# A change to a kernel

A Trainium2 kernel in Tile for eight cores. Each change is traced through the code before it is run; then its result is given, and at the end why.

## The inputs

From the reference program:

~~~python
kernel_name = 'mk_conv_attn_hybrid_d2_conv_nchw128_f0c822'
~~~

The reference program's inputs, by name, type and shape, before any split over the cores:

~~~text
x: bfloat16 [8, 128, 48, 48]
L0_conv_Wq: bfloat16 [128, 128]
L0_conv_bq: bfloat16 [128]
L0_conv_Wk: bfloat16 [128, 128]
L0_conv_bk: bfloat16 [128]
L0_conv_Wv: bfloat16 [128, 128]
L0_conv_bv: bfloat16 [128]
L0_conv_se_w1: bfloat16 [8, 128]
L0_conv_se_w2: bfloat16 [128, 8]
L0_conv_gamma: bfloat16 [1]
L1_ffn_router_w: bfloat16 [128, 8]
L1_ffn_router_b: bfloat16 [8]
L1_ffn_expert_w: bfloat16 [8, 128, 128]
L1_ffn_expert_b: bfloat16 [8, 128]
~~~

## The kernel

This version passes the check below.

~~~python
import heapq
from contextlib import ExitStack
from concourse import mybir, bass, masks
F32 = mybir.dt.float32
BF = mybir.dt.bfloat16
U32 = mybir.dt.uint32
ALU = mybir.AluOpType
ACT = mybir.ActivationFunctionType
N = 2304
C = 128
NB = N // 128
E = 8
L1_CHUNKS = [3] * 6
L2_CHUNKS = [3, 3, 3, 3, 3, 2, 1]
MAXB = 3
LOOKAHEAD = 2
def input_shard_spec():
    return {"x": (("core_a", "core_b", "hbm"), None, None, None)}
def spans(sizes):
    res, s = [], 0
    for n in sizes:
        res.append((s, n))
        s += n
    return res
def kernel(tc, ins, outs):
    nc = tc.nc
    out = outs[0]
    with ExitStack() as st:
        const = st.enter_context(tc.sbuf_pool(name="const", bufs=1))
        small = st.enter_context(tc.sbuf_pool(name="small", bufs=4))
        work = st.enter_context(tc.sbuf_pool(name="work", bufs=3))
        ppool = st.enter_context(tc.sbuf_pool(name="pp", bufs=8))
        ps_s = st.enter_context(tc.psum_pool(name="ps_s", bufs=3))
        ps_av = st.enter_context(tc.psum_pool(name="ps_av", bufs=2))
        ps_m = st.enter_context(tc.psum_pool(name="ps_m", bufs=3))
        def misc(shape, dt=F32):
            return ps_m.tile(shape, dt, name="misc", tag="misc")
        def load(name, shape, src, eng=None, dt=BF):
            tl = const.tile(shape, dt, name=name)
            (eng or nc.sync).dma_start(out=tl[:], in_=src)
            return tl
        x_sb = const.tile([C, N], BF, name="x_sb")
        xv = ins["x"].rearrange("b c h w -> (b c) (h w)")
        for k in range(6):
            nc.sync.dma_start(out=x_sb[:, k * 384:(k + 1) * 384], in_=xv[:, k * 384:(k + 1) * 384])
        warm = const.tile([C, 1], F32, name="warm")
        nc.vector.memset(warm[:], 0.0)
        nc.scalar.activation(warm[:], warm[:], ACT.Exp)
        blank = const.tile([C, 512], BF, name="blank")
        nc.vector.memset(blank[:], 0.0)
        def keep_warm(n, cols):
            wp = misc([C, 512])
            for _ in range(n):
                nc.tensor.matmul(wp[:, 0:cols], lhsT=blank[:, 0:128], rhs=blank[:, 0:cols], start=True, stop=True)
        wq = load("wq", [C, C], ins["L0_conv_Wq"][:, :])
        wk = load("wk", [C, C], ins["L0_conv_Wk"][:, :])
        bq = load("bq", [C, 1], ins["L0_conv_bq"][:].unsqueeze(1))
        wv = load("wv", [C, C], ins["L0_conv_Wv"][:, :])
        gam = load("gam", [C, 1], ins["L0_conv_gamma"][:].unsqueeze(0).to_broadcast([C, 1]))
        bv = load("bv", [C, 1], ins["L0_conv_bv"][:].unsqueeze(1))
        w1 = load("w1", [8, C], ins["L0_conv_se_w1"][:, :])
        w2 = load("w2", [C, 8], ins["L0_conv_se_w2"][:, :])
        rw = load("rw", [C, E], ins["L1_ffn_router_w"][:, :])
        rb = load("rb", [C, E], ins["L1_ffn_router_b"][:].unsqueeze(0).to_broadcast([C, E]))
        we = load("we", [C, E, C], ins["L1_ffn_expert_w"][:, :, :].rearrange("e d c -> d e c"))
        eb = load("eb", [E, C], ins["L1_ffn_expert_b"][:, :])
        gmat = const.tile([C, C], F32, name="gmat")
        nc.gpsimd.memset(gmat[:], 1.0 / 6.0)
        g3 = gmat[:].rearrange("p (q r) -> p q r", r=4)
        nc.gpsimd.affine_select(out=g3, in_=g3, pattern=[[-4, 32], [0, 4]], compare_op=ALU.is_ge, fill=0.0,
                                base=0, channel_multiplier=1)
        nc.gpsimd.affine_select(out=g3, in_=g3, pattern=[[4, 32], [0, 4]], compare_op=ALU.is_ge, fill=0.0,
                                base=3, channel_multiplier=-1)
        gmat2 = const.tile([C, C], F32, name="gmat2")
        nc.gpsimd.tensor_scalar(gmat2[:], gmat[:], 1.0 / 1536.0, None, op0=ALU.mult)
        epsc = const.tile([C, 3], F32, name="epsc")
        nc.gpsimd.memset(epsc[:], 0.0)
        nc.gpsimd.memset(epsc[:, 1:2], 1.5e-5)
        mhalf = const.tile([C, MAXB], F32, name="mhalf")
        nc.gpsimd.memset(mhalf[:], -0.5)
        ident = const.tile([C, C], BF, name="ident")
        masks.make_identity(nc, ident[:])
        identf = const.tile([C, C], F32, name="identf")
        nc.gpsimd.tensor_copy(identf[:], ident[:])
        iota8 = const.tile([C, E], U32, name="iota8")
        nc.gpsimd.iota(iota8[:], pattern=[[1, E]], base=0, channel_multiplier=0)
        v = const.tile([C, NB, 130], BF, name="v")
        nc.gpsimd.memset(v[:, :, 128:129], 1.0)
        s = const.tile([C, NB, 130], BF, name="s")
        nc.gpsimd.memset(s[:, :, 128:129], 1.0)
        stats = const.tile([C, 4, 6], F32, name="stats")
        for q, k in enumerate((0, 1, 4, 5)):
            nc.vector.bn_stats(stats[:, q, :], x_sb[:, k * 384:(k + 1) * 384])
        asum = const.tile([C, 2, 3], F32, name="asum")
        scrap = const.tile([C, 4, 384], BF, name="scrap")
        for q, k in enumerate((2, 3)):
            xs = x_sb[:, k * 384:(k + 1) * 384]
            nc.scalar.activation(scrap[:, 2 * q, :], xs, ACT.Identity, accum_out=asum[:, q, 0:1])
            nc.scalar.activation(scrap[:, 2 * q + 1, :], xs, ACT.Square, accum_out=asum[:, q, 1:2])
            nc.vector.tensor_scalar_mul(asum[:, q, 2:3], asum[:, q, 0:1], -1.0)
        mv = const.tile([C, 3], F32, name="mv")
        nc.vector.bn_aggr(mv[:, 0:2], stats[:].rearrange("p a b -> p (a b)"))
        nc.vector.scalar_tensor_tensor(mv[:, 1:2], mv[:, 0:1], mv[:, 0:1], mv[:, 1:2], op0=ALU.mult, op1=ALU.add)
        nc.vector.tensor_scalar_mul(mv[:, 2:3], mv[:, 0:1], -1.0)
        gps = misc([C, 3])
        def group_stats():
            nc.tensor.matmul(gps[:], lhsT=gmat[:], rhs=epsc[:], start=True, stop=False)
            for q in range(2):
                nc.tensor.matmul(gps[:], lhsT=gmat2[:], rhs=asum[:, q, :], start=False, stop=False)
            nc.tensor.matmul(gps[:], lhsT=gmat[:], rhs=mv[:], start=False, stop=True)
        aps = misc([C, C])
        at = const.tile([C, C], BF, name="at")
        ab = const.tile([C, 1], F32, name="ab")
        wvt = const.tile([C, C], BF, name="wvt")
        gst = const.tile([C, 3], F32, name="gst")
        ve = const.tile([C, 1], F32, name="ve")
        rstd = const.tile([C, 1], F32, name="rstd")
        xn = const.tile([C, N], BF, name="xn")
        def xn_chunk(k):
            sl = slice(k * 384, (k + 1) * 384)
            nc.vector.tensor_scalar(xn[:, sl], x_sb[:, sl], gst[:, 0:1], rstd[:, 0:1],
                                    op0=ALU.subtract, op1=ALU.mult)
        def fold_weights():
            nc.tensor.matmul(aps[:], lhsT=wq[:], rhs=wk[:], start=True, stop=True)
            nc.scalar.copy(at[:], aps[:])
            abps = misc([C, 1])
            nc.tensor.matmul(abps[:], lhsT=wk[:], rhs=bq[:], start=True, stop=True)
            nc.scalar.copy(ab[:], abps[:])
        def fold_values():
            wvps = misc([C, C], BF)
            nc.tensor.transpose(wvps[:], wv[:], ident[:])
            nc.vector.tensor_scalar_mul(wvt[:], wvps[:], gam[:, 0:1])
        g = const.tile([C, N], BF, name="g")
        def g_chunk(k):
            sl = slice(k * 384, (k + 1) * 384)
            gp = misc([C, 384])
            nc.tensor.matmul(gp[:], lhsT=at[:], rhs=xn[:, sl], start=True, stop=True)
            if k == 0:
                nc.scalar.activation(g[:, sl], gp[:], ACT.Identity, bias=ab[:, 0:1])
            else:
                nc.vector.tensor_scalar_add(g[:, sl], gp[:], ab[:, 0:1])
        def v_chunk(k):
            vp = misc([C, 3, C])
            for b in range(3):
                j = k * 3 + b
                nc.tensor.matmul(vp[:, b, :], lhsT=xn[:, j * 128:(j + 1) * 128], rhs=wvt[:], start=True, stop=True)
            nc.vector.tensor_copy(v[:, k * 3:(k + 1) * 3, 0:128], vp[:])
        xr = const.tile([C, N], F32, name="xr")
        xrt = const.tile([C, NB, C], F32, name="xrt")
        w1t = const.tile([C, 8], F32, name="w1t")
        w2t = const.tile([8, C], F32, name="w2t")
        ym = const.tile([C, 1], F32, name="ym")
        h1 = const.tile([8, 1], F32, name="h1")
        yr = const.tile([C, 1], F32, name="yr")
        alpha = const.tile([C, 1], F32, name="alpha")
        beta = const.tile([C, 1], F32, name="beta")
        def se_weights():
            w1ps = misc([C, 8], BF)
            nc.tensor.transpose(w1ps[:], w1[:], ident[0:8, 0:8])
            nc.vector.tensor_copy(w1t[:], w1ps[:])
            w2ps = misc([8, C], BF)
            nc.tensor.transpose(w2ps[:], w2[:], ident[:])
            nc.vector.tensor_copy(w2t[:], w2ps[:])
            nc.vector.tensor_add(ym[:], asum[:, 0, 0:1], asum[:, 1, 0:1])
            nc.vector.tensor_scalar(ym[:], ym[:], 1.0 / 2304.0, gst[:, 0:1], op0=ALU.mult, op1=ALU.subtract)
            nc.vector.scalar_tensor_tensor(ym[:], mv[:, 0:1], 2.0 / 3.0, ym[:], op0=ALU.mult, op1=ALU.add)
            nc.vector.tensor_mul(ym[:], ym[:], rstd[:])
        def se_hidden():
            h1p = misc([8, 1])
            nc.tensor.matmul(h1p[:], lhsT=w1t[:], rhs=ym[:], start=True, stop=True)
            nc.vector.tensor_scalar_max(h1[:], h1p[:], 0.0)
        def se_gate():
            h2p = misc([C, 1])
            nc.tensor.matmul(h2p[:], lhsT=w2t[:], rhs=h1[:], start=True, stop=True)
            ysig = const.tile([C, 1], F32, name="ysig")
            nc.scalar.activation(ysig[:], h2p[:], ACT.Tanh, scale=0.5)
            nc.vector.tensor_scalar(ysig[:], ysig[:], 0.5, 0.5, op0=ALU.mult, op1=ALU.add)
            nc.vector.tensor_mul(yr[:], ysig[:], rstd[:])
            nc.vector.tensor_scalar_add(alpha[:], yr[:], 1.0)
            gbv = const.tile([C, 1], F32, name="gbv")
            nc.vector.tensor_mul(gbv[:], gam[:], bv[:])
            nc.vector.scalar_tensor_tensor(beta[:], yr[:], gst[:, 2:3], gbv[:], op0=ALU.mult, op1=ALU.add)
            for k in range(6):
                sl = slice(k * 384, (k + 1) * 384)
                nc.gpsimd.tensor_scalar(xr[:, sl], x_sb[:, sl], alpha[:, 0:1], beta[:, 0:1],
                                        op0=ALU.mult, op1=ALU.add)
        def xr_chunk(k):
            xp = misc([C, 3, C])
            for b in range(3):
                j = k * 3 + b
                nc.tensor.transpose(xp[:, b, :], xr[:, j * 128:(j + 1) * 128], identf[:])
            nc.vector.tensor_copy(xrt[:, k * 3:(k + 1) * 3, :], xp[:])
        def norm_rows(src, b0, nb):
            mvb = small.tile([C, MAXB, 2], F32, name="mvb", tag="mvb")
            for b in range(nb):
                s6 = small.tile([C, 6], F32, name="s6", tag="s6")
                nc.vector.bn_stats(s6[:], src[:, b0 + b, :])
                nc.vector.bn_aggr(mvb[:, b, :], s6[:])
            ve_ = small.tile([C, MAXB], F32, name="ve_", tag="ve_")
            nc.vector.tensor_scalar_add(ve_[:, 0:nb], mvb[:, 0:nb, 1], 1e-5)
            rs = small.tile([C, MAXB], F32, name="rs", tag="rs")
            nc.gpsimd.tensor_tensor(rs[:, 0:nb], ve_[:, 0:nb], mhalf[:, 0:nb], op=ALU.pow)
            return mvb, rs
        t = const.tile([C, NB, C], F32, name="t")
        sT = const.tile([C, N], BF, name="sT")
        t2 = const.tile([C, NB, C], F32, name="t2")
        every = const.tile([C, 8, N], BF, name="every")
        rlall = const.tile([C, NB], F32, name="rlall")
        varall = const.tile([C, NB], F32, name="varall")
        ones = const.tile([C, 1], BF, name="ones")
        nc.gpsimd.memset(ones[:], 1.0)
        seen = const.tile([1, 8], F32, name="seen")
        mine = const.tile([1, 1], F32, name="mine")
        def pick_experts(hT, gates, nb):
            lp = misc([C, MAXB, E])
            for b in range(nb):
                nc.tensor.matmul(lp[:, b, :], lhsT=hT[:, b * 128:(b + 1) * 128], rhs=rw[:], start=True, stop=True)
            lg = small.tile([C, MAXB, E], F32, name="lg", tag="lg")
            nc.vector.tensor_add(lg[:, 0:nb], lp[:, 0:nb], rb[:].unsqueeze(1).to_broadcast([C, nb, E]))
            top = small.tile([C, MAXB, 8], F32, name="top", tag="top")
            idx = small.tile([C, MAXB, 8], U32, name="idx", tag="idx")
            for b in range(nb):
                nc.vector.max(top[:, b, :], lg[:, b, :])
            dd = small.tile([C, MAXB], F32, name="dd", tag="dd")
            nc.vector.tensor_sub(dd[:, 0:nb], top[:, 0:nb, 0], top[:, 0:nb, 1])
            th = small.tile([C, MAXB], F32, name="th", tag="th")
            nc.scalar.activation(th[:, 0:nb], dd[:, 0:nb], ACT.Tanh, scale=0.5)
            for b in range(nb):
                nc.vector.max_index(idx[:, b, :], top[:, b, :], lg[:, b, :])
            eq = small.tile([C, 2, MAXB, E], F32, name="eq", tag="eq")
            for r in range(2):
                nc.vector.tensor_tensor(eq[:, r, 0:nb], iota8[:].unsqueeze(1).to_broadcast([C, nb, E]),
                                        idx[:, 0:nb, r:r + 1].to_broadcast([C, nb, E]), op=ALU.is_equal)
            g2 = small.tile([C, 2, MAXB], F32, name="g2", tag="g2")
            nc.vector.tensor_scalar(g2[:, 0, 0:nb], th[:, 0:nb], 0.5, 0.5, op0=ALU.mult, op1=ALU.add)
            nc.vector.tensor_scalar(g2[:, 1, 0:nb], th[:, 0:nb], -0.5, 0.5, op0=ALU.mult, op1=ALU.add)
            nc.vector.tensor_mul(eq[:, :, 0:nb], eq[:, :, 0:nb],
                                 g2[:, :, 0:nb].unsqueeze(3).to_broadcast([C, 2, nb, E]))
            nc.vector.tensor_add(gates[:, 0:nb], eq[:, 0, 0:nb], eq[:, 1, 0:nb])
        def gather_to_out(cc, recv, part, sl):
            inc = cc.remote_dma_broadcast_einops(every[:, :, sl], part, remote_sem=recv, repeat="R p f -> S p R f")
            cc.wait_inc(recv, inc, acquire=[every[:, :, sl]])
            nc.sync.dma_start(out=out.rearrange("r c h w -> c r (h w)")[:, :, sl], in_=every[:, :, sl])
        def guard_count():
            ok = const.tile([C, NB], F32, name="ok")
            okb = const.tile([C, NB], BF, name="okb")
            nc.vector.tensor_scalar(ok[:], rlall[:], 1e-25, None, op0=ALU.is_ge)
            nc.vector.scalar_tensor_tensor(ok[:], rlall[:], 1e25, ok[:], op0=ALU.is_le, op1=ALU.mult)
            nc.vector.scalar_tensor_tensor(okb[:], varall[:], 2e-5, ok[:], op0=ALU.is_ge, op1=ALU.mult)
            fl = misc([1, NB])
            nc.tensor.matmul(fl[:], lhsT=ones[:], rhs=okb[:], start=True, stop=True)
            nc.vector.reduce_sum(mine[:], fl[:], axis=mybir.AxisListType.X)
        def guard_share():
            recv = cc.sems[len(L2_CHUNKS)]
            inc = cc.remote_dma_broadcast_einops(seen[:].unsqueeze(2), mine[:], remote_sem=recv,
                                                 repeat="R p f -> S p R f")
            cc.wait_inc(recv, inc, acquire=[seen[:]])
        def guard_flag():
            tot = const.tile([1, 1], F32, name="tot")
            nc.vector.reduce_sum(tot[:], seen[:], axis=mybir.AxisListType.X)
            bad = const.tile([1, 1], mybir.dt.int32, name="bad")
            nc.vector.tensor_scalar(bad[:], tot[:], 8.0 * N - 0.5, None, op0=ALU.is_lt)
            state["bad"] = bad
        def recompute():
            def attend(ib, queries, keys, vals):
                row, prow = xr, x_sb
                for k in range(6):
                    sp = ps_s.tile([C, 384], F32, name="sp", tag="sp")
                    nc.tensor.matmul(sp[:], lhsT=queries[:, bass.ds(ib * 128, 128)], rhs=keys[:, k * 384:(k + 1) * 384],
                                     start=True, stop=True)
                    nc.vector.tensor_copy(row[:, k * 384:(k + 1) * 384], sp[:])
                neg = small.tile([C, 1], F32, name="neg", tag="neg")
                nc.vector.reduce_max(neg[:], row[:], axis=mybir.AxisListType.X)
                nc.vector.tensor_scalar_mul(neg[:], neg[:], -1.0)
                nc.scalar.activation(prow[:], row[:], ACT.Exp, bias=neg[:, 0:1])
                av = ps_av.tile([C, MAXB, 129], F32, name="av", tag="av")
                for k in range(6):
                    tp = misc([C, 384], BF)
                    for b in range(3):
                        j = k * 3 + b
                        nc.tensor.transpose(tp[:, b * 128:(b + 1) * 128], prow[:, j * 128:(j + 1) * 128], ident[:])
                    pt = ppool.tile([C, 384], BF, name="p", tag="p")
                    nc.vector.tensor_copy(pt[:], tp[:])
                    for b in range(3):
                        j = k * 3 + b
                        nc.tensor.matmul(av[:, 0, :], lhsT=pt[:, b * 128:(b + 1) * 128], rhs=vals[:, j, 0:129],
                                         start=(j == 0), stop=(j == NB - 1))
                rl = small.tile([C, MAXB], F32, name="rl", tag="rl")
                nc.vector.reciprocal(rl[:, 0:1], av[:, 0, 128:129])
                return av, rl
            def normed_transpose(src, dst, dst_t):
                mvb, rs = norm_rows(src, 0, 1)
                nc.vector.tensor_scalar(dst, src[:, 0, :], mvb[:, 0, 0:1], rs[:, 0:1], op0=ALU.subtract, op1=ALU.mult)
                tp = misc([C, 384], BF)
                nc.tensor.transpose(tp[:, 0:128], dst, ident[:])
                nc.vector.tensor_copy(dst_t, tp[:, 0:128])
            tb = const.tile([C, 1, C], F32, name="tb")
            sb = const.tile([C, C], BF, name="sb")
            with tc.For_i(0, NB) as ib:
                av, rl = attend(ib, g, xn, v)
                nc.vector.scalar_tensor_tensor(tb[:, 0, :], av[:, 0, 0:128], rl[:, 0:1],
                                               xrt[:, bass.ds(ib, 1), :].rearrange("p a c -> p (a c)"),
                                               op0=ALU.mult, op1=ALU.add)
                nc.vector.tensor_copy(t[:, bass.ds(ib, 1), :], tb[:])
                normed_transpose(tb, sb[:], sT[:, bass.ds(ib * 128, 128)])
                nc.vector.tensor_copy(s[:, bass.ds(ib, 1), 0:128], sb[:].unsqueeze(1))
            with tc.For_i(0, NB) as ib:
                av, rl = attend(ib, sT, sT, s)
                nc.vector.scalar_tensor_tensor(tb[:, 0, :], av[:, 0, 0:128], rl[:, 0:1],
                                               t[:, bass.ds(ib, 1), :].rearrange("p a c -> p (a c)"),
                                               op0=ALU.mult, op1=ALU.add)
                hT = work.tile([C, 384], BF, name="hT", tag="hT")
                normed_transpose(tb, sb[:], hT[:, 0:128])
                gates = small.tile([C, MAXB, E], BF, name="gates", tag="gates")
                pick_experts(hT, gates, 1)
                gtp = misc([E, 384], BF)
                nc.tensor.transpose(gtp[:, 0:128], gates[:, 0, :], ident[:])
                gT = work.tile([E, 384], BF, name="gT", tag="gT")
                nc.scalar.copy(gT[:, 0:128], gtp[:, 0:128])
                yw = work.tile([C, E, C], BF, name="yw", tag="yw")
                zb = work.tile([C, MAXB, C], BF, name="z", tag="z")
                nc.vector.tensor_copy(zb[:, 0, :], tb[:, 0, :])
                for q in range(2):
                    yp = misc([C, 4, C])
                    nc.tensor.matmul(yp[:].rearrange("p e c -> p (e c)"), lhsT=hT[:, 0:128],
                                     rhs=we[:, q * 4:(q + 1) * 4, :].rearrange("p e c -> p (e c)"),
                                     start=True, stop=True)
                    nc.vector.tensor_tensor(yw[:, q * 4:(q + 1) * 4, :], yp[:],
                                            gates[:, 0, q * 4:(q + 1) * 4].unsqueeze(2).to_broadcast([C, 4, C]),
                                            op=ALU.mult)
                op = misc([C, MAXB, C])
                nc.tensor.matmul(op[:, 0, :], lhsT=eb[:], rhs=gT[:, 0:128], start=True, stop=False)
                nc.tensor.matmul(op[:, 0, :], lhsT=zb[:, 0, :], rhs=ident[:], start=False, stop=False)
                for e in range(E):
                    nc.tensor.matmul(op[:, 0, :], lhsT=yw[:, e, :], rhs=ident[:], start=False, stop=(e == E - 1))
                nc.scalar.copy(g[:, bass.ds(ib * 128, 128)], op[:, 0, :])
            with tc.collective(replica_groups=[list(range(8))], shared_outs=[every[:]], sems=1) as cc2:
                gather_to_out(cc2, cc2.sems[0], g[:], slice(0, N))
        def post1(k, b0, nb, av):
            rl = rlall[:, b0:b0 + nb]
            nc.vector.reciprocal(rl, av[:, 0:nb, 128])
            for b in range(nb):
                nc.vector.scalar_tensor_tensor(t[:, b0 + b, :], av[:, b, 0:128], rl[:, b:b + 1], xrt[:, b0 + b, :],
                                               op0=ALU.mult, op1=ALU.add)
            mvb, rs = norm_rows(t, b0, nb)
            nc.gpsimd.tensor_copy(varall[:, b0:b0 + nb], mvb[:, 0:nb, 1])
            for b in range(nb):
                nc.vector.tensor_scalar(s[:, b0 + b, 0:128], t[:, b0 + b, :], mvb[:, b, 0:1], rs[:, b:b + 1],
                                        op0=ALU.subtract, op1=ALU.mult)
            def transposes():
                tp = misc([C, 384], BF)
                for b in range(nb):
                    nc.tensor.transpose(tp[:, b * 128:(b + 1) * 128], s[:, b0 + b, 0:128], ident[:])
                nc.vector.tensor_copy(sT[:, b0 * 128:(b0 + nb) * 128], tp[:, 0:nb * 128])
            return [(5000, 200, transposes)]
        def post2(k, b0, nb, av, last):
            W = nb * 128
            rl = small.tile([C, MAXB], F32, name="rl", tag="rl")
            nc.vector.reciprocal(rl[:, 0:nb], av[:, 0:nb, 128])
            for b in range(nb):
                nc.vector.scalar_tensor_tensor(t2[:, b0 + b, :], av[:, b, 0:128], rl[:, b:b + 1], t[:, b0 + b, :],
                                               op0=ALU.mult, op1=ALU.add)
            mvb, rs = norm_rows(t2, b0, nb)
            hn = work.tile([C, MAXB, C], BF, name="hn", tag="hn")
            hT = work.tile([C, 384], BF, name="hT", tag="hT")
            gates = small.tile([C, MAXB, E], BF, name="gates", tag="gates")
            gT = work.tile([E, 384], BF, name="gT", tag="gT")
            oT = work.tile([C, 384], BF, name="oT", tag="oT")
            z = work.tile([C, MAXB, C], BF, name="z", tag="z")
            yws = [work.tile([C, E, C], BF, name="yw", tag="yw") for _ in range(nb)]
            for b in range(nb):
                nc.vector.tensor_scalar(hn[:, b, :], t2[:, b0 + b, :], mvb[:, b, 0:1], rs[:, b:b + 1],
                                        op0=ALU.subtract, op1=ALU.mult)
            if last:
                nc.gpsimd.tensor_copy(z[:, 0:nb, :], t2[:, b0:b0 + nb, :])
            def transposes():
                hp = misc([C, 384], BF)
                for b in range(nb):
                    nc.tensor.transpose(hp[:, b * 128:(b + 1) * 128], hn[:, b, :], ident[:])
                nc.scalar.copy(hT[:, 0:W], hp[:, 0:W])
            def router():
                pick_experts(hT, gates, nb)
            def gate_t():
                gtp = misc([E, 384], BF)
                for b in range(nb):
                    nc.tensor.transpose(gtp[:, b * 128:(b + 1) * 128], gates[:, b, :], ident[:])
                nc.scalar.copy(gT[:, 0:W], gtp[:, 0:W])
            def expert(b, q):
                def f():
                    yp = misc([C, 4, C])
                    nc.tensor.matmul(yp[:].rearrange("p e c -> p (e c)"), lhsT=hT[:, b * 128:(b + 1) * 128],
                                     rhs=we[:, q * 4:(q + 1) * 4, :].rearrange("p e c -> p (e c)"),
                                     start=True, stop=True)
                    nc.vector.tensor_tensor(yws[b][:, q * 4:(q + 1) * 4, :], yp[:],
                                            gates[:, b, q * 4:(q + 1) * 4].unsqueeze(2).to_broadcast([C, 4, C]),
                                            op=ALU.mult)
                return f
            def total(b):
                def f():
                    yw = yws[b]
                    nc.gpsimd.tensor_add(yw[:, 0:4], yw[:, 0:4], yw[:, 4:8])
                    nc.gpsimd.tensor_add(yw[:, 0:2], yw[:, 0:2], yw[:, 2:4])
                    nc.gpsimd.tensor_add(yw[:, 0], yw[:, 0], yw[:, 1])
                    nc.gpsimd.tensor_add(z[:, b, :], yw[:, 0], t2[:, b0 + b, :])
                return f
            def finish():
                op = misc([C, MAXB, C])
                for b in range(nb):
                    nc.tensor.matmul(op[:, b, :], lhsT=eb[:], rhs=gT[:, b * 128:(b + 1) * 128],
                                     start=(b == 0), stop=False)
                    nc.tensor.matmul(op[:, b, :], lhsT=z[:, b, :], rhs=ident[:], start=False,
                                     stop=(not last and b == nb - 1))
                    if last:
                        for e in range(E):
                            nc.tensor.matmul(op[:, b, :], lhsT=yws[b][:, e, :], rhs=ident[:], start=False,
                                             stop=(b == nb - 1 and e == E - 1))
                nc.scalar.copy(oT[:, 0:W], op[:, 0:nb, :].rearrange("p b c -> p (b c)"))
                gather_to_out(cc, cc.sems[k], oT[:, 0:W], slice(b0 * 128, (b0 + nb) * 128))
            d = 2600 + 800 * nb
            sched = [(d, 66 * nb, transposes), (d + 900, 20 * nb, router)]
            d += 2800 + 200 * nb
            sched.append((d + 700, 66 * nb, gate_t))
            gap = 700 if last else 1500
            for b in range(nb):
                for q in range(2):
                    sched.append((d, 262, expert(b, q)))
                    d += gap
                if not last:
                    sched.append((d - gap + 700, 0, total(b)))
            sched.append((d + 800, 660 * nb, finish) if last else (d + 1900, 132 * nb, finish))
            return sched
        steps = []
        for k, (b0, nb) in enumerate(spans(L1_CHUNKS)):
            steps += [(1, k, b0, nb, j) for j in range(NB)]
        for k, (b0, nb) in enumerate(spans(L2_CHUNKS)):
            steps += [(2, k, b0, nb, j) for j in range(NB)]
        ptiles = {}
        avs = {}
        def scores(i):
            layer, k, b0, nb, j = steps[i]
            W = nb * 128
            keys, queries = (xn, g) if layer == 1 else (sT, sT)
            sp = ps_s.tile([C, 384], F32, name="sp", tag="sp")
            nc.tensor.matmul(sp[:, 0:W], lhsT=keys[:, j * 128:(j + 1) * 128], rhs=queries[:, b0 * 128:b0 * 128 + W],
                             start=True, stop=True)
            p = ppool.tile([C, 384], BF, name="p", tag="p")
            nc.scalar.activation(p[:, 0:W], sp[:, 0:W], ACT.Exp, bias=(0.0 if layer == 1 else -128.0))
            ptiles[i] = p
        def accumulate(i):
            layer, k, b0, nb, j = steps[i]
            if j == 0:
                avs[layer, k] = ps_av.tile([C, MAXB, 129], F32, name="av", tag="av")
            av = avs[layer, k]
            p = ptiles.pop(i)
            vals = v if layer == 1 else s
            for b in range(nb):
                nc.tensor.matmul(av[:, b, :], lhsT=p[:, b * 128:(b + 1) * 128], rhs=vals[:, j, 0:129],
                                 start=(j == 0 and b == 0), stop=(j == NB - 1 and b == nb - 1))
        state = {}
        pending = []
        seq = [0]
        def due(time, cost, f):
            heapq.heappush(pending, (time, seq[0], cost, f))
            seq[0] += 1
        def step_cost(i):
            layer, k, b0, nb, j = steps[i]
            return max(66 * nb + nb * 66, 95 + 107 * nb)
        total = len(steps)
        with (tc.collective(replica_groups=[list(range(8))], shared_outs=[every[:], seen[:]],
                            sems=len(L2_CHUNKS) + 1) as cc,
              tc.manual_schedule(engines={mybir.EngineType.PE})):
            keep_warm(11, 512)
            group_stats()
            nc.vector.tensor_scalar(ve[:], gps[:, 0:1], gps[:, 2:3], gps[:, 1:2], op0=ALU.mult, op1=ALU.add)
            nc.vector.tensor_copy(gst[:], gps[:])
            nc.gpsimd.tensor_tensor(rstd[:], ve[:], mhalf[:, 0:1], op=ALU.pow)
            fold_weights()
            fold_values()
            keep_warm(6, 128)
            xn_chunk(0)
            g_chunk(0)
            v_chunk(0)
            xn_chunk(1)
            scores(0)
            scores(1)
            xn_chunk(2)
            for k in range(3, 6):
                due(200 + 900 * (k - 3), 0, (lambda k: lambda: xn_chunk(k))(k))
            for n, k in enumerate(range(1, 6)):
                due(250 + 1100 * n, 200, (lambda k: lambda: v_chunk(k))(k))
            due(1000, 140, se_weights)
            due(2600, 20, se_hidden)
            due(3600, 20, se_gate)
            for k in range(6):
                due(6000 + 1000 * k, 400, (lambda k: lambda: xr_chunk(k))(k))
            for k in range(1, 6):
                due(6200 + 7000 * (k - 1), 200, (lambda k: lambda: g_chunk(k))(k))
            clock = 0
            for i in range(total):
                if i + LOOKAHEAD < total:
                    scores(i + LOOKAHEAD)
                room = 330
                while pending and pending[0][0] <= clock and room > 0:
                    _, _, cost, f = heapq.heappop(pending)
                    f()
                    clock += cost
                    room -= cost
                layer, k, b0, nb, j = steps[i]
                accumulate(i)
                clock += step_cost(i)
                if j == NB - 1:
                    av = avs.pop((layer, k))
                    if layer == 1:
                        new = post1(k, b0, nb, av)
                        if k == len(L1_CHUNKS) - 1:
                            new += [(4800, 20, guard_count), (6500, 0, guard_share), (14000, 0, guard_flag)]
                    else:
                        new = post2(k, b0, nb, av, k >= len(L2_CHUNKS) - 3)
                    for d, cost, f in new:
                        due(clock + d, cost, f)
            while pending:
                heapq.heappop(pending)[3]()
        with tc.If(nc.values_load(state["bad"][:], min_val=0, max_val=1) != 0, preferred_fallthrough_block=False):
            recompute()
~~~

## The check

Each version is built for the chip and then run in the instruction-level simulator with its race detector on. The run must end, and the outputs must be finite and agree with the reference within bounds. A version can fail by a data race, a semaphore race, a deadlock, NaN or inf, wrong values, a read of memory that it has not written, or a refusal by the build. The simulator fills memory that was never written with NaN and refuses most reads of bytes that still belong to an earlier tile. Tile gives a tile its slot at its first write; tiles of one tag take their slots in the order in which the code first writes them, while other ready work may be reordered; a deadlock over slots is found when the kernel is built. The race detector takes semaphore waits and drains, with what follows from them, as order. Queue order serves between TensorE's matmuls and transposes, except in the row-tile case below; on another engine it does not order a compute instruction's write after an earlier compute instruction's read, whatever the distance. It also counts as data races, when nothing orders them, two engines on one PSUM bank and 32-partition quadrant, reads included; two matmuls from different row tiles of one tiling mode into one bank and quadrant; and two Pool instructions in which different Q7 cores both read or both write the same 16 partitions, the cores being counted from each operand's start partition. A wait on an engine's compute instruction covers its earlier compute instructions. Most reads of SBUF or PSUM bytes last written under another tensor's name are refused, padding included.

## Change 1, to the kernel above

~~~diff
--- before.py
+++ after.py
@@ -1,4 +1,3 @@
-import heapq
 from contextlib import ExitStack
 from concourse import mybir, bass, masks
 F32 = mybir.dt.float32
@@ -29,6 +28,7 @@
         const = st.enter_context(tc.sbuf_pool(name="const", bufs=1))
         small = st.enter_context(tc.sbuf_pool(name="small", bufs=4))
         work = st.enter_context(tc.sbuf_pool(name="work", bufs=3))
+        ywpool = st.enter_context(tc.sbuf_pool(name="yw", bufs=7))
         ppool = st.enter_context(tc.sbuf_pool(name="pp", bufs=8))
         ps_s = st.enter_context(tc.psum_pool(name="ps_s", bufs=3))
         ps_av = st.enter_context(tc.psum_pool(name="ps_av", bufs=2))
@@ -63,7 +63,10 @@
         rw = load("rw", [C, E], ins["L1_ffn_router_w"][:, :])
         rb = load("rb", [C, E], ins["L1_ffn_router_b"][:].unsqueeze(0).to_broadcast([C, E]))
         we = load("we", [C, E, C], ins["L1_ffn_expert_w"][:, :, :].rearrange("e d c -> d e c"))
-        eb = load("eb", [E, C], ins["L1_ffn_expert_b"][:, :])
+        eb = const.tile([C, C], BF, name="eb")
+        nc.gpsimd.memset(eb[:], 0.0)
+        nc.sync.dma_start(out=eb[0:E, :], in_=ins["L1_ffn_expert_b"][:, :])
+        gTs = const.tile([C, 3, 384], BF, name="gTs")
         gmat = const.tile([C, C], F32, name="gmat")
         nc.gpsimd.memset(gmat[:], 1.0 / 6.0)
         g3 = gmat[:].rearrange("p (q r) -> p q r", r=4)
@@ -207,6 +210,7 @@
         every = const.tile([C, 8, N], BF, name="every")
         rlall = const.tile([C, NB], F32, name="rlall")
         varall = const.tile([C, NB], F32, name="varall")
+        nc.gpsimd.memset(gTs[:], 0.0)
         ones = const.tile([C, 1], BF, name="ones")
         nc.gpsimd.memset(ones[:], 1.0)
         seen = const.tile([1, 8], F32, name="seen")
@@ -236,7 +240,10 @@
             nc.vector.tensor_scalar(g2[:, 1, 0:nb], th[:, 0:nb], -0.5, 0.5, op0=ALU.mult, op1=ALU.add)
             nc.vector.tensor_mul(eq[:, :, 0:nb], eq[:, :, 0:nb],
                                  g2[:, :, 0:nb].unsqueeze(3).to_broadcast([C, 2, nb, E]))
-            nc.vector.tensor_add(gates[:, 0:nb], eq[:, 0, 0:nb], eq[:, 1, 0:nb])
+            g32 = small.tile([C, MAXB, E], F32, name="g32", tag="g32")
+            nc.vector.tensor_add(g32[:, 0:nb], eq[:, 0, 0:nb], eq[:, 1, 0:nb])
+            nc.gpsimd.tensor_copy(gates[:, 0:nb], g32[:, 0:nb])
+            return g32
         def gather_to_out(cc, recv, part, sl):
             inc = cc.remote_dma_broadcast_einops(every[:, :, sl], part, remote_sem=recv, repeat="R p f -> S p R f")
             cc.wait_inc(recv, inc, acquire=[every[:, :, sl]])
@@ -312,22 +319,16 @@
                 hT = work.tile([C, 384], BF, name="hT", tag="hT")
                 normed_transpose(tb, sb[:], hT[:, 0:128])
                 gates = small.tile([C, MAXB, E], BF, name="gates", tag="gates")
-                pick_experts(hT, gates, 1)
+                g32 = pick_experts(hT, gates, 1)
                 gtp = misc([E, 384], BF)
                 nc.tensor.transpose(gtp[:, 0:128], gates[:, 0, :], ident[:])
-                gT = work.tile([E, 384], BF, name="gT", tag="gT")
-                nc.scalar.copy(gT[:, 0:128], gtp[:, 0:128])
-                yw = work.tile([C, E, C], BF, name="yw", tag="yw")
+                gT = gTs[:, 0, :]
+                nc.scalar.copy(gT[0:E, 0:128], gtp[:, 0:128])
+                yw = ywpool.tile([C, E, C], BF, name="yw", tag="yw")
                 zb = work.tile([C, MAXB, C], BF, name="z", tag="z")
                 nc.vector.tensor_copy(zb[:, 0, :], tb[:, 0, :])
                 for q in range(2):
-                    yp = misc([C, 4, C])
-                    nc.tensor.matmul(yp[:].rearrange("p e c -> p (e c)"), lhsT=hT[:, 0:128],
-                                     rhs=we[:, q * 4:(q + 1) * 4, :].rearrange("p e c -> p (e c)"),
-                                     start=True, stop=True)
-                    nc.vector.tensor_tensor(yw[:, q * 4:(q + 1) * 4, :], yp[:],
-                                            gates[:, 0, q * 4:(q + 1) * 4].unsqueeze(2).to_broadcast([C, 4, C]),
-                                            op=ALU.mult)
+                    gated(yw, hT, g32, 0, q, False)
                 op = misc([C, MAXB, C])
                 nc.tensor.matmul(op[:, 0, :], lhsT=eb[:], rhs=gT[:, 0:128], start=True, stop=False)
                 nc.tensor.matmul(op[:, 0, :], lhsT=zb[:, 0, :], rhs=ident[:], start=False, stop=False)
@@ -352,9 +353,23 @@
                 for b in range(nb):
                     nc.tensor.transpose(tp[:, b * 128:(b + 1) * 128], s[:, b0 + b, 0:128], ident[:])
                 nc.vector.tensor_copy(sT[:, b0 * 128:(b0 + nb) * 128], tp[:, 0:nb * 128])
-            return [(5000, 200, transposes)]
-        def post2(k, b0, nb, av, last):
+            return [(5000, 200, transposes, 0)]
+        def gated(yw, hT, g32, b, q, on_act):
+            yp = misc([C, 4, C])
+            nc.tensor.matmul(yp[:].rearrange("p e c -> p (e c)"), lhsT=hT[:, b * 128:(b + 1) * 128],
+                             rhs=we[:, q * 4:(q + 1) * 4, :].rearrange("p e c -> p (e c)"), start=True, stop=True)
+            if on_act:
+                for e in range(4):
+                    nc.scalar.activation(yw[:, q * 4 + e, :], yp[:, e, :], ACT.Copy,
+                                         scale=g32[:, b, q * 4 + e:q * 4 + e + 1])
+            else:
+                nc.vector.tensor_tensor(yw[:, q * 4:(q + 1) * 4, :], yp[:],
+                                        g32[:, b, q * 4:(q + 1) * 4].unsqueeze(2).to_broadcast([C, 4, C]),
+                                        op=ALU.mult)
+        def post2(k, b0, nb, av):
             W = nb * 128
+            tail = len(L2_CHUNKS) - 1 - k
+            on_pe = (2,) if tail >= 3 else (0, 1, 2)
             rl = small.tile([C, MAXB], F32, name="rl", tag="rl")
             nc.vector.reciprocal(rl[:, 0:nb], av[:, 0:nb, 128])
             for b in range(nb):
@@ -364,37 +379,31 @@
             hn = work.tile([C, MAXB, C], BF, name="hn", tag="hn")
             hT = work.tile([C, 384], BF, name="hT", tag="hT")
             gates = small.tile([C, MAXB, E], BF, name="gates", tag="gates")
-            gT = work.tile([E, 384], BF, name="gT", tag="gT")
+            gT = gTs[:, k % 3, :]
             oT = work.tile([C, 384], BF, name="oT", tag="oT")
             z = work.tile([C, MAXB, C], BF, name="z", tag="z")
-            yws = [work.tile([C, E, C], BF, name="yw", tag="yw") for _ in range(nb)]
+            yws = [ywpool.tile([C, E, C], BF, name="yw", tag="yw") for _ in range(nb)]
+            state = {}
             for b in range(nb):
                 nc.vector.tensor_scalar(hn[:, b, :], t2[:, b0 + b, :], mvb[:, b, 0:1], rs[:, b:b + 1],
                                         op0=ALU.subtract, op1=ALU.mult)
-            if last:
-                nc.gpsimd.tensor_copy(z[:, 0:nb, :], t2[:, b0:b0 + nb, :])
             def transposes():
                 hp = misc([C, 384], BF)
                 for b in range(nb):
                     nc.tensor.transpose(hp[:, b * 128:(b + 1) * 128], hn[:, b, :], ident[:])
                 nc.scalar.copy(hT[:, 0:W], hp[:, 0:W])
+                for b in range(nb):
+                    if b in on_pe:
+                        nc.gpsimd.tensor_copy(z[:, b, :], t2[:, b0 + b, :])
             def router():
-                pick_experts(hT, gates, nb)
+                state["g32"] = pick_experts(hT, gates, nb)
             def gate_t():
                 gtp = misc([E, 384], BF)
                 for b in range(nb):
                     nc.tensor.transpose(gtp[:, b * 128:(b + 1) * 128], gates[:, b, :], ident[:])
-                nc.scalar.copy(gT[:, 0:W], gtp[:, 0:W])
+                nc.scalar.copy(gT[0:E, 0:W], gtp[:, 0:W])
             def expert(b, q):
-                def f():
-                    yp = misc([C, 4, C])
-                    nc.tensor.matmul(yp[:].rearrange("p e c -> p (e c)"), lhsT=hT[:, b * 128:(b + 1) * 128],
-                                     rhs=we[:, q * 4:(q + 1) * 4, :].rearrange("p e c -> p (e c)"),
-                                     start=True, stop=True)
-                    nc.vector.tensor_tensor(yws[b][:, q * 4:(q + 1) * 4, :], yp[:],
-                                            gates[:, b, q * 4:(q + 1) * 4].unsqueeze(2).to_broadcast([C, 4, C]),
-                                            op=ALU.mult)
-                return f
+                return lambda: gated(yws[b], hT, state["g32"], b, q, tail <= 1 and q == 1)
             def total(b):
                 def f():
                     yw = yws[b]
@@ -405,29 +414,27 @@
                 return f
             def finish():
                 op = misc([C, MAXB, C])
+                mms = [(op[:, 0:nb, :].rearrange("p b c -> p (b c)"), eb[:], gT[:, 0:W])]
                 for b in range(nb):
-                    nc.tensor.matmul(op[:, b, :], lhsT=eb[:], rhs=gT[:, b * 128:(b + 1) * 128],
-                                     start=(b == 0), stop=False)
-                    nc.tensor.matmul(op[:, b, :], lhsT=z[:, b, :], rhs=ident[:], start=False,
-                                     stop=(not last and b == nb - 1))
-                    if last:
-                        for e in range(E):
-                            nc.tensor.matmul(op[:, b, :], lhsT=yws[b][:, e, :], rhs=ident[:], start=False,
-                                             stop=(b == nb - 1 and e == E - 1))
+                    mms.append((op[:, b, :], z[:, b, :], ident[:]))
+                    if b in on_pe:
+                        mms += [(op[:, b, :], yws[b][:, e, :], ident[:]) for e in range(E)]
+                for n, (o, lhsT, rhs) in enumerate(mms):
+                    nc.tensor.matmul(o, lhsT=lhsT, rhs=rhs, start=(n == 0), stop=(n == len(mms) - 1))
                 nc.scalar.copy(oT[:, 0:W], op[:, 0:nb, :].rearrange("p b c -> p (b c)"))
                 gather_to_out(cc, cc.sems[k], oT[:, 0:W], slice(b0 * 128, (b0 + nb) * 128))
-            d = 2600 + 800 * nb
-            sched = [(d, 66 * nb, transposes), (d + 900, 20 * nb, router)]
-            d += 2800 + 200 * nb
-            sched.append((d + 700, 66 * nb, gate_t))
-            gap = 700 if last else 1500
+            d = 2600 + 700 * nb
+            sched = [(d, 66 * nb, transposes, 0), (d + 1000, 20 * nb, router, 0)]
+            d += 2900 + 200 * nb
+            sched.append((d + 800, 66 * nb, gate_t, 0))
+            gap = 700 if tail <= 2 else 1000
             for b in range(nb):
                 for q in range(2):
-                    sched.append((d, 262, expert(b, q)))
+                    sched.append((d, 262, expert(b, q), tail > 2))
                     d += gap
-                if not last:
-                    sched.append((d - gap + 700, 0, total(b)))
-            sched.append((d + 800, 660 * nb, finish) if last else (d + 1900, 132 * nb, finish))
+                if b not in on_pe:
+                    sched.append((d - gap + 700, 0, total(b), tail > 2))
+            sched.append((d + 700, 66 * nb + 528 * len([b for b in range(nb) if b in on_pe]), finish, tail > 2))
             return sched
         steps = []
         for k, (b0, nb) in enumerate(spans(L1_CHUNKS)):
@@ -458,10 +465,11 @@
                                  start=(j == 0 and b == 0), stop=(j == NB - 1 and b == nb - 1))
         state = {}
         pending = []
-        seq = [0]
-        def due(time, cost, f):
-            heapq.heappush(pending, (time, seq[0], cost, f))
-            seq[0] += 1
+        seq = []
+        def due(time, cost, f, held=0):
+            pending.append((time, len(seq), cost, f, held))
+            pending.sort(key=lambda e: e[:2])
+            seq.append(0)
         def step_cost(i):
             layer, k, b0, nb, j = steps[i]
             return max(66 * nb + nb * 66, 95 + 107 * nb)
@@ -499,13 +507,19 @@
             for i in range(total):
                 if i + LOOKAHEAD < total:
                     scores(i + LOOKAHEAD)
+                layer, k, b0, nb, j = steps[i]
                 room = 330
-                while pending and pending[0][0] <= clock and room > 0:
-                    _, _, cost, f = heapq.heappop(pending)
+                quiet = layer == 2 and j < 7
+                for entry in list(pending):
+                    time, _, cost, f, held = entry
+                    if time > clock or room <= 0:
+                        break
+                    if held and quiet:
+                        continue
+                    pending.remove(entry)
                     f()
                     clock += cost
                     room -= cost
-                layer, k, b0, nb, j = steps[i]
                 accumulate(i)
                 clock += step_cost(i)
                 if j == NB - 1:
@@ -513,12 +527,12 @@
                     if layer == 1:
                         new = post1(k, b0, nb, av)
                         if k == len(L1_CHUNKS) - 1:
-                            new += [(4800, 20, guard_count), (6500, 0, guard_share), (14000, 0, guard_flag)]
+                            new += [(5600, 20, guard_count, 0), (8000, 0, guard_share, 0), (16000, 0, guard_flag, 0)]
                     else:
-                        new = post2(k, b0, nb, av, k >= len(L2_CHUNKS) - 3)
-                    for d, cost, f in new:
-                        due(clock + d, cost, f)
+                        new = post2(k, b0, nb, av)
+                    for d, cost, f, held in new:
+                        due(clock + d, cost, f, held)
             while pending:
-                heapq.heappop(pending)[3]()
+                pending.pop(0)[3]()
         with tc.If(nc.values_load(state["bad"][:], min_val=0, max_val=1) != 0, preferred_fallthrough_block=False):
             recompute()
~~~

### Trace

1. The diff in order.
   - `heapq` goes; `pending` becomes a sorted list.
   - `ywpool` (7 slots) takes tag "yw".
   - `eb` becomes [128,128], zeroed, with 8 rows loaded. `gTs` [128,3,384] is zeroed.
   - `pick_experts` returns a new F32 tile `g32`, and `gates` is a GpSimd copy of it.
   - `recompute` uses `gTs` and `gated`.
   - `post1` returns 4-tuples. `gated` can run on ScalarE.
   - `post2` uses `on_pe`, a local `state`, a z copy inside `transposes`, `gT = gTs[:, k % 3, :]`, a wide first matmul in `finish`, and new times.
   - The dispatch loop gains `held`/`quiet`.
   - The guard entries move from 4800/6500/14000 to 5600/8000/16000.

2. `eb` and `gTs`. The first `finish` matmul contracts 128 rows. `eb` rows 8–127 come from `nc.gpsimd.memset(eb[:], 0.0)` and rows 0–7 from the DMA, which Tile orders after the memset. `gTs` rows 8–127 come from its memset, and rows 0–7 from `nc.scalar.copy(gT[0:E, 0:W], ...)`. Every byte read has a writer under its own name.

3. Does `k % 3` overwrite a slice still needed? Chunk 3 (nb=3, tail 3) has d=4700, then 8200, then 14200 after six experts, so `finish` is at 14900 past its end. Chunk 6 ends at least 7488+5562+3636=16686 past that point, and its `gate_t` is later still. Slice 0 is read by `finish` of chunk 3 first.

4. `g32` and `gated`. `g32` is written by VectorE in `router`, whose time (d+1000=5700) precedes the experts at 8200, and `router` is not held. `state["g32"]` is looked up at call time. The local `state` in `post2` does not touch the outer one that `guard_flag` fills. The ScalarE path reads a PSUM `yp` with an F32 [C,1] scale; the Trainium skill's ScalarE page allows per-partition pointer scales and PSUM operands. GpSimd copies only SBUF to SBUF here.

5. `finish`. `op` is 3×128 F32 = 1536 bytes, one bank. The first matmul covers `op[:, 0:nb, :]` with start=True; the rest accumulate on written columns. For `on_pe=(2,)`, z[:,2] comes from the copy in `transposes`, and z[:,0:2] from `total`. Each block receives bias, residual and eight experts once.

6. Could "yw" slots lock up? A full chunk lasts about 7488 plus 2754 of inserted cost, roughly 10200. Experts of chunk k+1 start near 18400 from the end of chunk k, after `finish` of k at 14900. Chunks 4, 5 and 6 need 3+2+1=6 slots. Tile 14 in write order needs tile 7 (chunk 2), which is already released. No cycle.

7. Dispatch list. `list(pending)` is sorted by (time, seq); `f` never pushes; `break` uses the updated clock. A skipped held entry stays in place. Arity matches everywhere: `due` stores five fields, and `new` carries four.

8. The moved guard entries change the clock. Do other entries depend on their 20 units? The last layer-1 chunk gives `(5000, 200, transposes, 0)`, which writes sT blocks 15–17: `nc.vector.tensor_copy(sT[:, b0 * 128:(b0 + nb) * 128], ...)` with b0=15. Let B be the clock when it is queued, so layer 2 step j=0 begins at B.

9. Step cost in chunk 0 of layer 2 (nb=3): max(198+198, 95+321)=416. Other entries left over: `g_chunk(5)` at 34200 and `xr_chunk(5)` at 11000 are both long past, since layer 1 takes at least 108×416=44928. The chunk 4 `transposes` falls due 5000 into a 7488 chunk, so it is gone. Only `transposes` and the three guards are pending.

10. Trips before the change.
    - j=11 starts at B+4576, and nothing is due.
    - j=12 starts at B+4992. `guard_count` (4800) runs and adds 20, so the clock is B+5012. `transposes` (5000) then satisfies the test with room 310 and runs at j=12.
    - j=13 begins with `scores` for j=15, after the write in code order.

11. Trips after the change.
    - j=12 starts at B+4992. The first pending entry is `transposes` at B+5000, so `time > clock` breaks. Nothing runs; `guard_count` is now at B+5600.
    - j=13 starts at B+5408. The loop first executes `scores(i + LOOKAHEAD)`, which is j=15, reading `keys[:, j * 128:(j + 1) * 128]` = sT[:, 1920:2048]. Only afterwards does the pending loop reach `transposes`.

12. Does anything else write sT[:, 1920:2048] earlier? sT is a `const` tile with no memset. Layer-1 chunks 0–4 write blocks 0–14, columns 0–1919. `recompute` writes it only after the main loop. PE is under `manual_schedule`, so its order is code order, and Tile's dependencies follow code order: the later VectorE copy is merely a write after this read. The matmul therefore loads stationary columns that nothing has written.

13. Remaining effect: blocks 16 and 17 are scored at j=14 and j=15, after `transposes`, so only block 15 for the first layer-2 chunk is affected. That one matmul suffices; Exp of its result would go into the AV sums too.

14. Weighing. The clock arithmetic is fixed at build time, so the early read happens on every schedule. The slots, `gTs` slices, `g32` and the wide bias matmul all hold. The forecast is a read of never-written sT bytes by the j=15 scores matmul of the first layer-2 chunk; NaN further down the path would be its consequence.

Verdict before the run: it reads memory that it has not written, or goes out of bounds (chance of passing: 4 in 100).

### Result

The version read memory that it had not written, or went out of bounds.

~~~text
concourse.bass_interp.WorkerFailure: Worker process crashed during simulation: 1 (exit code 1), 2 (exit code 1), 3 (exit code 1), 4 (exit code 1), 5 (exit code 1), 6 (exit code 1), 7 (exit code 1), 8 (exit code 1)
Worker 1 raised RuntimeError: Attempt to read data for sbuf tensor sT_217 (id: 53) accessed memory that's uninitialized
(The other workers' errors are in this exception's `raised`, and on stderr.)
~~~

## Trying a fix

Steps 8 to 11 found this fault. The message's uninitialized `sT_217` is `sT`, whose block 15 `transposes` writes only after `scores` for j=15 has been issued. `transposes` needs its own due time before that trip, whatever time `guard_count` has.

~~~diff
--- before.py
+++ after.py
@@ -354,5 +354,5 @@
                     nc.tensor.transpose(tp[:, b * 128:(b + 1) * 128], s[:, b0 + b, 0:128], ident[:])
                 nc.vector.tensor_copy(sT[:, b0 * 128:(b0 + nb) * 128], tp[:, 0:nb * 128])
-            return [(5000, 200, transposes, 0)]
+            return [(4500, 200, transposes, 0)]
         def gated(yw, hT, g32, b, q, on_act):
             yp = misc([C, 4, C])
~~~

In the first layer-2 chunk j=11 starts at B+4576, so `transposes` runs there, two trips before `scores` reads block 15, and one trip is spare. Earlier chunks shift by a step or two; `g_chunk` entries keep thousands of clock units before their use. No tile or space is added. A second fault could hide in the new `yw` slots or the ScalarE gating, but both recount as sound. Chance of passing: 88 in 100.

The patched version passed the check.

The run confirms that block 15 now has its writer before its reader; it does not test 4500 on a chip. The patch cures the fault: `transposes` no longer depends on the clock units that `guard_count` adds. All of the change stays. What goes is some distance between the end of each layer-1 chunk and its transposes on PE. Putting `guard_count` back at 4800 would also restore the order, but only through its 20 units.

## Why change 1 failed

The rule is from the code: Tile's dependencies follow code order, so a copy that is emitted after the matmul is only a write after that read, and no wait can supply the data. Before the change nothing but the 20 units of `guard_count` protected the read. A chip (not run) would use leftover SBUF bytes in that chunk, and the guards, which read only layer-1 `rlall` and `varall`, would not see it.

The trace in hindsight. Steps 8 to 11 decided it: step 8 asked whether other entries relied on the moved guards' 20 units, and steps 10 and 11 followed the trips, with numbers that all recount. Step 12 closed the search for an earlier writer. The run settles the outcome and the tensor. That the read is the block 15 matmul rests on the arithmetic, since the message gives no columns; the pass of the patched version agrees with it. That version differs only in the 4500, so the other changes cleared in steps 2 to 7 raise no objection from the check there.

To carry over. When deferred work is emitted by a simulated clock, moving or delaying one entry can shift when another is emitted. Recount, trip by trip, that each producer is still emitted before the first read that uses its data, reads issued ahead included.
